# A change to a kernel

A Trainium2 kernel in Tile. Each change is traced through the code before it is run; then its result is given, and at the end why.

## The kernel

This version passes the check below. Parts that the changes do not touch are left out, as marked.

~~~python
from contextlib import ExitStack
import concourse.bass as bass
import concourse.tile as tile
from concourse import bass_isa, mybir
from concourse.masks import make_identity
from concourse._compat import with_exitstack
F32 = mybir.dt.float32
F32R = mybir.dt.float32r
BF16 = mybir.dt.bfloat16
I32 = mybir.dt.int32
I8 = mybir.dt.int8
I16 = mybir.dt.int16
AF = mybir.ActivationFunctionType
ALU = mybir.AluOpType
AX = mybir.AxisListType
PSUM = bass.MemoryType.PSUM
DRAM = bass.MemoryType.DRAM
# ... lines 18 to 23 stand in the diff
SLOPE2 = 0.2
ABSENT, PRESENT, FIRST = -127.0, 1.0, 2.0
CLAMP = 1.0
F_MAX = 30.0
W_MAX = 1.0e10
TINY = 1.0e-30
@with_exitstack
def fast_layers(
    ctx: ExitStack,
    tc: tile.TileContext,
    x_in: bass.AP,
    adj: bass.AP,
    w0: bass.AP,
    w_nb1T: bass.AP,
    b_nb1: bass.AP,
    w_line1T: bass.AP,
    b_line1: bass.AP,
    w2: bass.AP,
    a1: bass.AP,
    a2: bass.AP,
    w_self: bass.AP,
    b_self: bass.AP,
    w_nb3: bass.AP,
# ... lines 47 to 51 left out
):
    nc = tc.nc
    N, D = x_in.shape
    H, _, O = w2.shape
    NC = -(-N // R)
    NF = D // P
    O1 = O + 1
    last_rows = N - (NC - 1) * R
    assert last_rows <= TAIL and TAIL + last_rows <= R
    def rows(c):
        return min(R, N - c * R)
    def move(engine, dst, src):
        if dst.shape[0] == last_rows:
            cut = last_rows // 16 * 16
            engine.dma_start(dst[:cut], src[:cut])
            engine.dma_start(dst[cut:], src[cut:])
        else:
            engine.dma_start(dst, src)
    sizes = [4, 4, 4, 4, 3, 3]
    assert sum(sizes) == NC
    groups = [list(range(sum(sizes[:g]), sum(sizes[: g + 1]))) for g in range(len(sizes))]
    KMAX = max(sizes)
    WG = KMAX * R
# ... lines 75 to 85 stand in the diff
    nc.gpsimd.memset(ident1, 1.0)
    nc.vector.tensor_copy(ident1[:, :R], ident[:, :R])
    ones = const.tile([P, 1], F32, name="ones")
    nc.gpsimd.memset(ones, 1.0)
    eps = const.tile([P, 1], F32, name="eps")
    nc.gpsimd.memset(eps, EPS)
    deg = const.tile([P, NC], F32, name="deg")
    nc.gpsimd.memset(deg, 1.0)
    ind = const.tile([P, NC], F32, name="ind")
    nc.gpsimd.memset(ind, 0.0)
    signs = const.tile([P, NC, len(groups)], F32, name="signs")
    nc.gpsimd.memset(signs, 0.0)
    limit = const.tile([P, 1], F32, name="limit")
    nc.gpsimd.memset(limit, NEIGHBORS - 0.5)
    f12 = const.tile([P, NC, 2 * H], F32, name="f12")
    nc.gpsimd.memset(f12, 0.0)
    index = const.tile([P, NC], F32, name="index")
    nc.gpsimd.iota(
        index, pattern=[[R, NC]], base=0, channel_multiplier=1, allow_small_or_imprecise_dtypes=True
    )
    nc.gpsimd.iota(
        index[TAIL:, NC - 1 :],
        pattern=[[0, 1]],
        base=(NC - 1) * R,
# ... lines 110 to 112 left out
    def load_weight(pool, src, name, tag=None, k=NF):
        w = pool.tile([P, k, src.shape[1]], F32, name=name, tag=tag or name)
        for i in range(k):
            nc.sync.dma_start(w[:, i], src[i * P : (i + 1) * P, :])
        return w
    def load_row(pool, src, name, tag=None):
        t = pool.tile([P, D], F32, name=name, tag=tag or name)
        nc.sync.dma_start(t, bass.AP(tensor=src.tensor, offset=src.offset, ap=[[0, P], [1, D]]))
# ... lines 121 to 124 left out
    def norm(xc, n):
# ... lines 126 to 129 left out
        rs = small.tile([P, 1], F32, name="ln_rs")
# ... lines 131 to 137 left out
    def relu_T(hn, n):
        pt = ps.tile([P, NF, R], F32, name="hT_ps", tag="ps")
# ... lines 140 to 144 left out
    def staged(count, *stages):
        for step in range(count + max(lag for lag, _ in stages)):
            for lag, fn in stages:
                if 0 <= step - lag < count:
                    fn(step - lag)
    def dense(src, product_of, twice=True, more=()):
        kept = {}
        def size(c):
            return R if twice else rows(c)
        def load(c):
            kept[c] = load_x(src, c, twice=twice)
        def normalize(c):
            kept[c] = kept[c], norm(kept[c], size(c))
        def transpose(c):
            kept[c] = kept[c][0], relu_T(kept[c][1], size(c))
        def multiply(c):
            product_of(c, *kept.pop(c), size(c))
        return (0, load), (1, normalize), (2, transpose), (3, multiply), *more
# ... lines 163 to 176 left out
    def load_x(src, c, name="x", pool=None, bufs=6, twice=False):
        n = rows(c)
        t = (pool or common).tile([P, D], F32, name=name, bufs=bufs)
        if twice and c == NC - 1:
            nc.gpsimd.memset(t[:R], 0.0)
            move(nc.sync, t[TAIL : TAIL + n, :], src[c * R : c * R + n, :])
        move(nc.sync, t[:n], src[c * R : c * R + n, :])
        return t
    bias3 = dram.tile([1, D], F32, name="bias3")
    fused = [dram.tile([D, D], F32, name=f"fused{i}") for i in range(2)]
    with tc.tile_pool(name="pre", bufs=2) as pre:
        ws = [load_weight(pre, w_self, "ws")]
# ... lines 189 to 196 left out
        for i in range(2):
            wsT = pre.tile([P, NF, D], F32, name="wsT")
            for f in range(NF):
                pt = ps.tile([P, NF, P], F32, name="wsT_ps", tag="ps")
                for k in range(NF):
                    nc.tensor.transpose(pt[:, k, :], ws[i][:, f, k * P : (k + 1) * P], ident)
                nc.scalar.copy(wsT[:, :, f * P : (f + 1) * P], pt)
            wf = pre.tile([P, NF, D], F32, name="wf")
            for f in range(NF):
                po = ps.tile([P, D], F32, name="fused_ps", tag="ps")
                for k in range(NF):
                    nc.tensor.matmul(
                        po,
                        wsT[:, k, f * P : (f + 1) * P],
                        wc[:, i * NF + k, :],
                        start=(k == 0),
                        stop=(k == NF - 1),
                    )
                nc.vector.tensor_copy(wf[:, f, :], po)
            nc.gpsimd.dma_start(fused[i].rearrange("(k p) o -> p k o", p=P), wf)
        part = pre.tile([P, D], F32, name="part", bufs=1)
        nc.vector.tensor_scalar(part, wc[:, 0, :], bcol[:, 0:1], None, op0=ALU.mult)
        for k in range(1, 2 * NF):
            nc.vector.scalar_tensor_tensor(
                part, wc[:, k, :], bcol[:, k : k + 1], part, op0=ALU.mult, op1=ALU.add
            )
        pb = ps.tile([P, D], F32, name="bias3_ps", tag="ps")
# ... lines 224 to 230 stand in the diff
        g, k = where[m]
        v = vT[g][:n, k, cs[0] * R : (cs[-1] + 1) * R]
        return v.rearrange("p (c r) -> p c r", r=R)
    def by_chunk(t, cs):
        return t[:, : len(cs) * R].rearrange("p (c r) -> p c r", r=R)
    def matmuls(acc, parts, weight, k, m):
        q = 2 if m < NC - 1 else 1
        for i in range(q):
            nc.tensor.matmul(
                acc[:R],
                weight[:, k * R : (k + 1) * R],
                parts[:, i, :],
# ... lines 243 to 245 left out
    def aggregate(weight_of, parts, before, after, lead=2):
        units = [(g, m) for g in range(len(groups)) for m in range(NC)]
        weight, loaded, acc = {}, {}, {}
        def make(i):
            g, m = units[i]
            weight[i] = weight_of(m, groups[g])
        def multiply(i):
            g, m = units[i]
            cs = groups[g]
            if m == 0:
                for c in cs:
                    acc[c] = ps.tile([P, D], F32, name="acc", tag="ps")
            for k, c in enumerate(cs):
                matmuls(acc[c], parts[m], weight[i], k, m)
            del weight[i]
            if m == NC // 2:
                loaded.update((c, before(c)) for c in cs)
            if g and m < len(groups[g - 1]):
                c = groups[g - 1][m]
                after(c, acc.pop(c), loaded.pop(c))
        staged(len(units), (0, make), (lead, multiply))
        for c in groups[-1]:
            after(c, acc.pop(c), loaded.pop(c))
    x1 = dram.tile([N, D], F32, name="x1")
    x2 = dram.tile([N, D], F32, name="x2")
    x3 = dram.tile([N, D], F32, name="x3")
# ... lines 272 to 278 stand in the diff
        def product0(c, xc, hT, n):
            po = ps.tile([P, D], F32, name="h0_ps", tag="ps")
            product(po, hT, w0s, n)
            h0[c] = halves(ring, po, c)
        with tc.tile_pool(name="l0", bufs=2) as wk:
            units = [(g, m) for g in range(len(groups)) for m in range(NC)]
            tiles, acc, sums, xs = {}, {}, {}, {}
            def load0(i):
                g, m = units[i]
                if i == 2 * NC:
                    l1_weights.extend(
                        load_weight(weights, w, name, tag="w")
                        for w, name in ((w_nb1T, "wn"), (w_line1T, "wl"))
                    )
                cs, n, gw = groups[g], rows(m), width(groups[g])
                ai = wk.tile([R, WG], I32, name="ai", bufs=4)
                block = adj[m * R : m * R + n, cs[0] * R : cs[0] * R + gw]
                if m == NC - 1:
                    nc.gpsimd.memset(ai[:, :gw], 0)
                    move(nc.sync, ai[TAIL : TAIL + n, :gw], block)
                move(nc.sync, ai[:n, :gw], block)
                tiles[i] = ai
            def count0(i):
# ... lines 302 to 321 left out
                sign = wk.tile([R, WG], BF16, name="sign", bufs=1)
                nc.scalar.activation(
# ... lines 324 to 327 left out
                    scale=-1.0,
# ... lines 329 to 331 left out
            def multiply0(i):
                g, m = units[i]
                cs, n = groups[g], rows(m)
                K = len(cs)
                ar, ab = tiles.pop(i)
                if m == 0:
                    for c in cs:
                        acc[c] = ps.tile([P, D], F32, name="acc", tag="ps")
                    sums[g] = wk.tile([R, KMAX, NC], F32, name="sums")
# ... lines 341 to 345 left out
                pt = ps.tile([P, KMAX, P], F32, name="vT_ps", tag="ps")
# ... lines 347 to 365 left out
                for k, c in enumerate(cs):
                    n = rows(c)
                    xc = xs.pop(c)
                    r = common.tile([P, D], F32, name="y", tag="t", bufs=3)
                    if k % 2:
                        nc.vector.tensor_scalar(
                            r[:n],
                            acc.pop(c)[:n],
# ... lines 374 to 376 left out
                            op1=ALU.mult,
                        )
                    else:
                        nc.scalar.activation(
                            r[:n], acc.pop(c)[:n], AF.Relu, scale=nrm[:n, k : k + 1]
                        )
                    nc.gpsimd.tensor_tensor(xc[:n], xc[:n], r[:n], ALU.add)
                    move(nc.scalar, x1[c * R : c * R + n, :], xc[:n])
            def first_dense(lag, fn):
                return lag, lambda i: fn(i) if i < NC else None
            staged(
                len(units),
                (0, load0),
                *[first_dense(lag, fn) for lag, fn in dense(x_in, product0)],
# ... lines 391 to 397 stand in the diff
        h1 = {}
        g, k = where[NC - 1]
        move(nc.sync, vT[g][TAIL : TAIL + last_rows, k, :], vT[g][:last_rows, k, :])
        rdeg = const.tile([P, NC], F32, name="rdeg")
        nc.vector.tensor_scalar(rdeg, deg, 1.0, None, op0=ALU.max)
        nc.vector.reciprocal(rdeg, rdeg)
        rcnt = const.tile([P, NC], F32, name="rcnt")
        nc.vector.tensor_scalar(rcnt, deg, float(NEIGHBORS), 1.0, op0=ALU.min, op1=ALU.max)
        nc.vector.reciprocal(rcnt, rcnt)
        last = const.tile([P, NC], F32, name="last")
        nc.vector.tensor_reduce(last, signs, AX.X, ALU.add)
        nc.vector.tensor_scalar(last, last, float(N), 0.5, op0=ALU.add, op1=ALU.mult)
        lastr = wk.tile([R, NC * R], I16, name="lastr")
        for k in range(0, NC, KMAX):
            pt = ps.tile([P, KMAX * R], F32, name="last_ps", tag="ps")
            for c in range(k, min(NC, k + KMAX)):
                nc.tensor.transpose(
                    pt[:R, (c - k) * R : (c - k + 1) * R],
                    last[:R, c : c + 1].to_broadcast([R, R]),
                    ident[:R, :R],
                )
            w = (min(NC, k + KMAX) - k) * R
            nc.scalar.copy(lastr[:, k * R : k * R + w], pt[:R, :w])
        def product1(c, xc, hT, size):
# ... lines 422 to 425 left out
            po = ps.tile([P, D], F32, name="line_ps", tag="ps")
# ... lines 427 to 434 left out
        staged(NC, *dense(x1, product1))
        w2s = weights.tile([P, NF, H, O], F32, name="w2s", tag="w")
        for f in range(NF):
            nc.sync.dma_start(w2s[:, f], w2[:, f * P : (f + 1) * P, :].rearrange("h p o -> p h o"))
        def weight1(m, cs):
            kt = wk.tile([R, WG], F32R, name="kt", bufs=3)
            nc.vector.scalar_tensor_tensor(
                by_chunk(kt, cs),
                lastr[:, cs[0] * R : (cs[-1] + 1) * R].rearrange("p (c r) -> p c r", r=R),
                index[:R, m : m + 1],
                pattern(m, cs),
                op0=ALU.is_ge,
                op1=ALU.mult,
            )
            return kt
        def after1(c, acc, xc):
            n = rows(c)
            y = common.tile([P, D], F32, name="y", tag="t", bufs=3)
            nc.vector.scalar_tensor_tensor(
                y[:n], acc[:n], rcnt[:n, c : c + 1], bn[:n], op0=ALU.mult, op1=ALU.add
            )
            nc.vector.scalar_tensor_tensor(
                y[:n], y[:n], SLOPE1, y[:n], op0=ALU.mult, op1=ALU.max
# ... lines 458 to 488 stand in the diff
                nc.vector.tensor_reduce(f[:n, i, :], t[:n], AX.X, ALU.add)
            nc.vector.tensor_scalar(
                f12[:n, c, :],
                f[:n].rearrange("p i h -> p (i h)"),
                F_MAX + 1.0,
                -F_MAX - 1.0,
                op0=ALU.min,
# ... lines 496 to 621 stand in the diff
        )
        h3 = {}
        def product3(c, xc, hT, size):
            n = rows(c)
            pn = ps.tile([P, D], F32, name="nb3_ps", tag="ps")
            product(pn, hT, wn, size)
            h3[c] = halves(ring, pn, c)
            po = ps.tile([P, D], F32, name="self_ps", tag="ps")
            product(po, hT, ws, size)
            y = common.tile([P, D], F32, name="y", tag="t", bufs=3)
# ... lines 632 to 637 stand in the diff
            return kt
        def before3(c):
            return load_x(x3, c), load_x(s3, c, name="sc", pool=wk, bufs=4)
        def after3(c, acc, loaded):
            n = rows(c)
            xc, sc = loaded
            nc.vector.scalar_tensor_tensor(
                sc[:n], acc[:n], rdeg[:n, c : c + 1], sc[:n], op0=ALU.mult, op1=ALU.add
            )
            nc.vector.scalar_tensor_tensor(
                xc[:n], sc[:n], 0.0, xc[:n], op0=ALU.max, op1=ALU.add
            )
            move(nc.scalar, out[c * R : c * R + n, :], xc[:n])
        aggregate(weight3, h3, before3, after3)
@with_exitstack
def general_layers(
    ctx: ExitStack,
    tc: tile.TileContext,
    x_in: bass.AP,
    adj: bass.AP,
    w0: bass.AP,
    w_nb1T: bass.AP,
# ... lines 660 to 672 left out
):
    nc = tc.nc
    N, D = x_in.shape
    H, _, O = w2.shape
    NC = -(-N // P)
    GW = 512
    NF = D // P
    JPG = GW // P
    def rows(c):
        return min(P, N - c * P)
    groups = [
# ... lines 684 to 686 left out
    const = ctx.enter_context(tc.tile_pool(name="const", bufs=1))
    xpool = ctx.enter_context(tc.tile_pool(name="xpool", bufs=1))
    small = ctx.enter_context(tc.tile_pool(name="small", bufs=3))
    ident = const.tile([P, P], F32, name="ident")
# ... lines 691 to 693 left out
    ones = const.tile([P, P], F32, name="ones")
# ... lines 695 to 697 left out
    deg = const.tile([P, NC], F32, name="deg")
# ... lines 699 to 703 left out
    vT = [xpool.tile([P, len(cs), N], I8, name=f"vT{g}") for g, (_, _, cs) in enumerate(groups)]
    def load_weight(pool, src, name, k=NF):
        w = pool.tile([P, k, src.shape[1]], F32, name=name)
        nc.scalar.dma_start(w, src.rearrange("(k p) o -> p k o", p=P))
        return w
    def load_row(pool, src, name):
        t = pool.tile([P, D], F32, name=name)
        nc.scalar.dma_start(t, bass.AP(tensor=src.tensor, offset=src.offset, ap=[[0, P], [1, D]]))
        return t
    def norm_relu(c, dst):
# ... lines 714 to 720 left out
        rs = small.tile([P, 1], F32, name="ln_rs")
# ... lines 722 to 724 left out
    def transpose_rows(pool, psum, src, n, tag):
        pt = psum.tile([P, NF, P], F32, name=f"{tag}_ps", tag="tr")
# ... lines 727 to 731 left out
    def spread(psum, dst, col, cs):
        for k in range(0, len(cs), JPG):
            part = cs[k : k + JPG]
            pt = psum.tile([P, JPG * P], F32, name="spread_ps", tag="tr")
# ... lines 736 to 748 left out
    with tc.tile_pool(name="l0c", bufs=1) as cp, tc.tile_pool(name="l0w", bufs=2) as wk, tc.tile_pool(
        name="l0acc", bufs=1, space=PSUM
    ) as pacc, tc.tile_pool(name="l0ps", bufs=2, space=PSUM) as ps:
        w0s = load_weight(cp, w0, "w0s")
        for g, (g0, gw, cs) in enumerate(groups):
            sup = [pacc.tile([P, GW], F32, name=f"sup{f}") for f in range(NF)]
            part = wk.tile([P, GW], F32, name="part")
            for m in range(NC):
# ... lines 757 to 775 left out
                mask = wk.tile([P, GW], BF16, name="mask")
# ... lines 777 to 794 left out
                pt = ps.tile([P, JPG, P], BF16, name="vt_ps", tag="tr")
# ... lines 796 to 826 left out
                r = wk.tile([P, D], F32, name="r0")
# ... lines 828 to 830 left out
    nc.vector.tensor_scalar(rdeg, deg, 1.0, None, op0=ALU.max)
    nc.vector.reciprocal(rdeg, rdeg)
    empty = const.tile([P, NC], F32, name="empty")
    nc.vector.tensor_scalar(empty, deg, 0.5, None, op0=ALU.is_lt)
    filled = const.tile([P, NC], F32, name="filled")
    nc.vector.tensor_scalar(filled, deg, 0.5, None, op0=ALU.is_gt)
    def aggregate(wk, pacc, g, level, after=None):
        g0, gw, _ = groups[g]
        agg = [pacc.tile([P, GW], F32, name=f"agg{f}") for f in range(NF)]
        for m in range(NC):
            n = rows(m)
            src = vT[m // JPG][:n, m % JPG, g0 : g0 + gw]
            kt = wk.tile([P, GW], F32, name="kt", bufs=3)
            nc.vector.tensor_scalar(kt[:n, :gw], src, level, None, op0=ALU.is_ge)
            if after is not None:
                after(src)
            for f in range(NF):
                nc.tensor.matmul(
                    agg[f][:, :gw],
                    h[:n, m, f * P : (f + 1) * P],
                    kt[:n, :gw],
                    start=(m == 0),
                    stop=(m == NC - 1),
                )
        return agg
    def mean(wk, ps, agg, g, col):
        _, gw, cs = groups[g]
        rb = wk.tile([P, GW], F32, name="rb", bufs=1)
# ... lines 859 to 863 left out
    with tc.tile_pool(name="l1c", bufs=1) as cp, tc.tile_pool(name="l1w", bufs=2) as wk, tc.tile_pool(
        name="l1acc", bufs=1, space=PSUM
    ) as pacc, tc.tile_pool(name="l1ps", bufs=2, space=PSUM) as ps:
        wl = load_weight(cp, w_line1T, "wl")
        wn = load_weight(cp, w_nb1T, "wn")
# ... lines 869 to 871 left out
        nc.vector.tensor_scalar(rcnt, deg, float(NEIGHBORS), 1.0, op0=ALU.min, op1=ALU.max)
# ... lines 873 to 877 left out
        for g, (g0, gw, cs) in enumerate(groups):
# ... lines 879 to 902 left out
    O1 = O + 1
    with tc.tile_pool(name="l2c", bufs=1) as cp:
        wh = cp.tile([P, NC, H, O1], F32, name="wh")
# ... lines 906 to 908 left out
        f2 = cp.tile([P, NC, H], F32, name="f2")
# ... lines 910 to 914 left out
        with tc.tile_pool(name="l2p", bufs=1) as pp, tc.tile_pool(name="l2pw", bufs=2) as wk, tc.tile_pool(
            name="l2pps", bufs=2, space=PSUM
        ) as ps:
            w2s = pp.tile([P, NF, H, O], F32, name="w2s")
# ... lines 919 to 964 left out
        cuts = [round(i * NC / NG2) for i in range(NG2 + 1)]
        WMAX = max(b - a for a, b in zip(cuts, cuts[1:])) * P
        NPC = 2
# ... lines 968 to 970 left out
        with tc.tile_pool(name="l2w", bufs=1) as wk, tc.tile_pool(
            name="l2acc", bufs=2, space=PSUM
        ) as pacc, tc.tile_pool(name="l2ps", bufs=4, space=PSUM) as ps:
            def width(cs):
                return min(N, (cs[-1] + 1) * P) - cs[0] * P
            def pattern(m, c0, w):
                return vT[m // JPG][: rows(m), m % JPG, c0 * P : c0 * P + w]
# ... lines 978 to 1043 left out
            def finish(item, acc):
                c0, cs, hd = item
                w, K = width(cs), len(cs)
                ot = wk.tile([O1, WMAX], F32, name="ot")
                for p, lo, hi in pieces(w):
                    nc.scalar.copy(ot[:, lo:hi], acc[p][:, : hi - lo])
                u = wk.tile([P, K, O1], F32, name="u")
                for k in range(0, K, JPG):
                    part = cs[k : k + JPG]
                    pt = ps.tile([P, JPG, O1], F32, name="out_ps", tag="tr")
                    for j, c in enumerate(part):
                        n = rows(c)
                        nc.tensor.transpose(
                            pt[:n, j, :], ot[:, (k + j) * P : (k + j) * P + n], ident[:O1, :O1]
                        )
                        nc.vector.scalar_tensor_tensor(
                            u[:n, k + j, :],
                            whsum[:n, hd, :],
                            empty[:n, c : c + 1],
                            pt[:n, j, :],
                            op0=ALU.mult,
                            op1=ALU.add,
                        )
                rs = wk.tile([P, K, 1], F32, name="rs")
                y = wk.tile([P, K, O], F32, name="y")
                e = wk.tile([P, K, O], F32, name="e")
                th = wk.tile([P, K, O], F32, name="th")
                for k, q, n in runs(cs):
                    s = slice(k, k + q)
                    xs = x[:n, c0 + k : c0 + k + q, hd * O : (hd + 1) * O]
                    nc.vector.reciprocal(rs[:n, s], u[:n, s, O:O1])
                    nc.vector.tensor_tensor(
                        y[:n, s], u[:n, s, :O], rs[:n, s].to_broadcast([n, q, O]), ALU.mult
                    )
                    nc.vector.tensor_scalar(e[:n, s], y[:n, s], 0.0, None, op0=ALU.min)
                    nc.scalar.activation(th[:n, s], e[:n, s], AF.Tanh, scale=0.5)
                    nc.scalar.activation(e[:n, s], e[:n, s], AF.Exp)
                    nc.vector.scalar_tensor_tensor(
                        e[:n, s], e[:n, s], 1.0, th[:n, s], op0=ALU.add, op1=ALU.mult
                    )
                    nc.vector.scalar_tensor_tensor(
                        e[:n, s], y[:n, s], 0.0, e[:n, s], op0=ALU.max, op1=ALU.add
                    )
                    nc.gpsimd.tensor_tensor(xs, xs, e[:n, s], ALU.add)
# ... lines 1088 to 1112 left out
    with tc.tile_pool(name="l3h", bufs=1) as hp3, tc.tile_pool(name="l3c", bufs=1) as cp, tc.tile_pool(
        name="l3w", bufs=1
    ) as wk, tc.tile_pool(name="l3acc", bufs=1, space=PSUM) as pacc, tc.tile_pool(
# ... lines 1116 to 1118 left out
        ws = load_weight(cp, w_self, "ws")
        wn = load_weight(cp, w_nb3, "wn3")
# ... lines 1121 to 1128 left out
        for g, (g0, gw, cs) in enumerate(groups):
# ... lines 1130 to 1172 left out
    with tc.tile_pool(name="verdict", bufs=1) as pool:
        verdict = pool.tile([1, 1], I32, name="verdict")
# ... lines 1175 to 1184 left out
def kernel(**inputs):
# ... lines 1186 to 1189 left out
    arrays, args = {}, []
    for name in _INS:
# ... lines 1192 to 1194 left out
        args.append(
            nc.dram_tensor(f"in_{name}", a.shape, mybir.dt.from_np(a.dtype), kind="ExternalInput").ap()
        )
    shape = arrays["in_x"].shape
# ... lines 1199 to 1203 left out
~~~

## The check

Each version is built for the chip and then run in the instruction-level simulator with its race detector on. The run must end, and the outputs must be finite and agree with the reference within bounds. A version can fail by a data race, a semaphore race, a deadlock, NaN or inf, wrong values, a read of memory that it has not written, or a refusal by the build. The simulator fills memory that was never written with NaN and refuses most reads of bytes that still belong to an earlier tile. Tile gives a tile its slot at its first write; tiles of one tag take their slots in the order in which the code first writes them, while other ready work may be reordered; a deadlock over slots is found when the kernel is built.

## Change 1, to the kernel above

~~~diff
--- before.py
+++ after.py
@@ -18,6 +18,7 @@
 P = 128
 R = 126
 TAIL = 64
+RING = 14
 EPS = 1e-5
 NEIGHBORS = 64
 SLOPE1 = 0.01
@@ -75,11 +76,16 @@
     def width(cs):
         return min(N, (cs[-1] + 1) * R) - cs[0] * R
     const = ctx.enter_context(tc.tile_pool(name="const", bufs=1))
-    common = ctx.enter_context(tc.tile_pool(name="common", bufs=2))
     small = ctx.enter_context(tc.tile_pool(name="small", bufs=4))
     weights = ctx.enter_context(tc.tile_pool(name="weights", bufs=2))
     dram = ctx.enter_context(tc.tile_pool(name="dram", bufs=1, space=DRAM))
-    ps = ctx.enter_context(tc.tile_pool(name="ps", bufs=8, space=PSUM))
+    def open_front():
+        nonlocal front, common, ps
+        front = ctx.enter_context(ExitStack())
+        common = front.enter_context(tc.tile_pool(name="common", bufs=2, reuse_waits="tile"))
+        ps = front.enter_context(tc.tile_pool(name="ps", bufs=8, space=PSUM, reuse_waits="tile"))
+    front = common = ps = None
+    open_front()
     ident = const.tile([P, P], F32, name="ident")
     make_identity(nc, ident)
     ident1 = const.tile([P, P], BF16, name="ident1")
@@ -224,7 +230,7 @@
         nc.tensor.matmul(pb[:1], ones, part, start=True, stop=True)
         nc.vector.tensor_tensor(bc[:1], pb[:1], bc[:1], ALU.add)
         nc.gpsimd.dma_start(bias3, bc[:1])
-    vpool = ctx.enter_context(tc.tile_pool(name="vpool", bufs=1))
+    vpool = ctx.enter_context(tc.tile_pool(name="vpool", bufs=1, side="right"))
     vT = [vpool.tile([R, len(cs), NC * R], I8, name=f"vT{g}") for g, cs in enumerate(groups)]
     where = {c: (g, k) for g, cs in enumerate(groups) for k, c in enumerate(cs)}
     def pattern(m, cs, n=R):
@@ -272,7 +278,7 @@
     s3 = dram.tile([N, D], F32, name="s3")
     rT = dram.tile([H, NC * R], F32, name="rT")
     with ExitStack() as ring_ctx:
-        ring = ring_ctx.enter_context(tc.tile_pool(name="ring", bufs=NC - 1))
+        ring = ring_ctx.enter_context(tc.tile_pool(name="ring", bufs=NC - 1, side="right"))
         w0s = load_weight(weights, w0, "w0s", tag="w")
         h0 = {}
         l1_weights = []
@@ -391,7 +397,7 @@
                 (3, count0),
                 (4, multiply0),
             )
-        wk = ring_ctx.enter_context(tc.tile_pool(name="l1", bufs=1))
+        wk = ring_ctx.enter_context(tc.tile_pool(name="l1", bufs=1, side="right"))
         bl = load_row(wk, b_line1, "bl")
         bn = load_row(wk, b_nb1, "bn")
         wn, wl = l1_weights
@@ -458,31 +464,74 @@
             )
             nc.gpsimd.tensor_tensor(xc[:n], xc[:n], y[:n], ALU.add)
             move(nc.scalar, x2[c * R : c * R + n, :], xc[:n])
-        aggregate(weight1, h1, lambda c: load_x(x1, c), after1)
-    with tc.tile_pool(name="l2", bufs=1) as cp:
-        l2p = ExitStack()
-        pp = l2p.enter_context(tc.tile_pool(name="l2p", bufs=2))
-        wh = cp.tile([R, NC, H, O1], F32, name="wh")
-        nc.gpsimd.memset(wh[:, :, :, O:O1].rearrange("p c h o -> p c (h o)"), 1.0)
-        ef = cp.tile([R, NC, H], F32, name="ef")
-        eg = cp.tile([R, NC, H], F32, name="eg")
+        wmax = const.tile([P, 2], F32, name="wmax")
+        def before1(c):
+            if c == 2 * KMAX:
+                for i, op in enumerate((ALU.max, ALU.min)):
+                    nc.vector.tensor_reduce(
+                        wmax[:, i : i + 1], w2s.rearrange("p f h o -> p (f h o)"), AX.X, op
+                    )
+            return load_x(x1, c)
+        aggregate(weight1, h1, before1, after1)
+    HP = H // 2
+    W1 = 2 * O1
+    l2 = ExitStack()
+    wk = l2.enter_context(tc.tile_pool(name="l2", bufs=1, side="right"))
+    whd = dram.tile([NC * R, H * O1], F32, name="whd")
+    scales = wk.tile([R, HP, NC, 4], F32, name="scales")
+    u = wk.tile([R, NC, H], F32, name="u")
+    pairs = [(p, i) for p in range(HP) for i in range(NC // 2)]
+    tables = {}
+    built = {}
+    def build_product(p, i, parts):
+        raw = wk.tile([R, 2, 4, O1], F32, name="raw", bufs=2)
+        for k, src in parts:
+            q = src.shape[1] // 2
+            nc.gpsimd.tensor_tensor(
+                raw[:, k : k + q].rearrange("p m (h e) o -> p (m h) e o", e=2),
+                src.unsqueeze(2).to_broadcast([R, 2 * q, 2, O1]),
+                scales[:, p, 2 * i + k : 2 * i + k + q, :]
+                .rearrange("p m (h e) -> p (m h) e", e=2)
+                .unsqueeze(3)
+                .to_broadcast([R, 2 * q, 2, O1]),
+                ALU.mult,
+            )
+        built[p, i] = raw
+    def build_first(p, i):
+        t = wk.tile([R, 2, 4, 2, O1], F32R, name="table", bufs=RING)
+        nc.scalar.copy(
+            t[:, :, :, 0, :].rearrange("p m e o -> p (m e) o"),
+            built[p, i].rearrange("p m e o -> p (m e) o"),
+        )
+        tables[p, i] = t
+    def build_second(p, i, eng):
+        t = tables[p, i]
+        v = t.rearrange("p m e q o -> p (m e) q o")
+        eng.tensor_tensor(
+            v[:, :, 1, :],
+            built.pop((p, i)).rearrange("p m e o -> p (m e) o"),
+            v[:, :, 0, :].bitcast(F32),
+            ALU.subtract,
+        )
+        tables[p, i] = t.rearrange("p m e q o -> p m (e q o)")
+    with tc.tile_pool(name="l2p", bufs=2) as pp:
+        whs = [pp.tile([R, H, O1], F32, name=f"wh{i}", bufs=1) for i in range(4)]
+        for t in whs:
+            nc.gpsimd.memset(t, 1.0)
         ar = [load_row(pp, a, f"arow{i}") for i, a in enumerate((a1, a2))]
-        wmax = small.tile([P, 2], F32, name="wmax")
-        for i, op in enumerate((ALU.max, ALU.min)):
-            nc.vector.tensor_reduce(
-                wmax[:, i : i + 1], w2s.rearrange("p f h o -> p (f h o)"), AX.X, op
-            )
         def product2(c, xc, hT, n):
             po = ps.tile([P, D], F32, name="wh_ps", tag="ps")
             product(po, hT, w2s.rearrange("p f h o -> p f (h o)"), n)
-            nc.scalar.copy(wh[:n, c, :, :O], po[:n].rearrange("p (h o) -> p h o", h=H))
+            wh = whs[c % 4]
+            nc.scalar.copy(wh[:n, :, :O], po[:n].rearrange("p (h o) -> p h o", h=H))
+            nc.sync.dma_start(whd[c * R : (c + 1) * R, :], wh.rearrange("p h o -> p (h o)"))
             f = small.tile([P, 2, H], F32, name="f")
             for i in range(2):
-                t = pp.tile([R, H, O], F32, name="wh_a", bufs=4)
+                t = pp.tile([R, H, O], F32, name="wh_a", bufs=2)
                 eng = nc.gpsimd if i else nc.vector
                 eng.tensor_tensor(
                     t[:n],
-                    wh[:n, c, :, :O],
+                    wh[:n, :, :O],
                     ar[i][:n].rearrange("p (h o) -> p h o", h=H),
                     ALU.mult,
                 )
@@ -496,126 +545,297 @@
                 op1=ALU.max,
             )
         def row2(c):
-            n = rows(c)
             pf = ps.tile([P, R], F32, name="f_ps", tag="ps")
             nc.tensor.transpose(pf[:H], f12[:R, c, :H], ident[:R, :R])
             row = pp.tile([H, R], F32, name="row")
-            nc.scalar.copy(row, pf[:H])
+            nc.scalar.mul(row, pf[:H], -1.0)
             nc.scalar.dma_start(rT[:, c * R : (c + 1) * R], row)
-        staged(NC, *dense(x2, product2, False, [(5, row2)]))
-        nc.scalar.activation(ef, f12[:R, :, H:], AF.Exp)
-        nc.scalar.activation(eg, f12[:R, :, H:], AF.Exp, scale=SLOPE2)
-        bad = const.tile([P, 7], F32, name="bad")
-        nc.vector.tensor_reduce(bad[:, 0:1], ind, AX.X, ALU.add)
-        nc.vector.tensor_reduce(bad[:, 1:2], deg, AX.X, ALU.add)
-        nc.vector.tensor_tensor(bad[:, 0:1], bad[:, 0:1], bad[:, 1:2], ALU.subtract)
-        nc.vector.tensor_reduce(bad[:, 2:3], deg, AX.X, ALU.min)
-        nc.vector.tensor_scalar(bad[:, 2:3], bad[:, 2:3], 0.5, None, op0=ALU.is_lt)
-        for i, (op, over, sign) in enumerate(((ALU.max, ALU.is_gt, 1), (ALU.min, ALU.is_lt, -1))):
-            f = bad[:, 3 + i : 4 + i]
-            nc.vector.tensor_reduce(f, f12.rearrange("p c h -> p (c h)"), AX.X, op)
-            nc.vector.tensor_scalar(f, f, sign * F_MAX, None, op0=over)
-            nc.vector.tensor_scalar(
-                bad[:, 5 + i : 6 + i], wmax[:, i : i + 1], sign * W_MAX, None, op0=over
-            )
-        nc.vector.tensor_reduce(bad[:, 1:2], bad[:, 2:], AX.X, ALU.max)
-        pv = ps.tile([P, 2], F32, name="verdict_ps", tag="ps")
-        nc.tensor.matmul(pv[:1], ones, bad[:, 0:2], start=True, stop=True)
-        differ = small.tile([1, 2], F32, name="differ")
-        nc.vector.tensor_scalar(
-            differ[:, 0:1], pv[:1, 0:1], float(N - P * NC), None, op0=ALU.not_equal
+        def tables2(c):
+            if c % 2 == 0:
+                return
+            f2 = f12[:R, c - 1 : c + 1, H:].rearrange("p c (h e) -> p c h e", e=2)
+            for e, scale in ((slice(0, 4, 3), 1.0), (slice(1, 3), SLOPE2)):
+                nc.scalar.activation(
+                    scales[:, :, c - 1 : c + 1, e].rearrange("p h c e -> p c h e"),
+                    f2,
+                    AF.Exp,
+                    scale=scale,
+                )
+            build_product(0, c // 2, [(k, whs[(c - 1 + k) % 4][:, :2, :]) for k in range(2)])
+        def first2(c):
+            if c % 2:
+                build_first(0, c // 2)
+                build_second(0, c // 2, nc.gpsimd)
+        staged(
+            NC, *dense(x2, product2, False, [(5, row2), (5, tables2), (6, first2)])
         )
-        nc.vector.tensor_copy(differ[:, 1:2], pv[:1, 1:2])
-        nc.vector.tensor_tensor(verdict, differ[:, 0:1], differ[:, 1:2], ALU.add)
-        ws = load_weight(weights, fused[0], "wfs", tag="w")
-        wn = load_weight(weights, fused[1], "wfn", tag="w")
-        l2p.close()
-        l2w = ExitStack()
-        wk = l2w.enter_context(tc.tile_pool(name="l2w", bufs=2))
-        cuts = [round(i * NC / 3) for i in range(4)]
-        spans = [list(range(a, b)) for a, b in zip(cuts, cuts[1:])]
-        WM = max(len(cs) for cs in spans) * R
-        HALF = KMAX
-        def finish(cs, hd, acc):
+        nc.scalar.activation(u, f12[:R, :, :H], AF.Exp, scale=1.0 - SLOPE2)
+    ws = load_weight(weights, fused[0], "wfs", tag="w")
+    wn = load_weight(weights, fused[1], "wfn", tag="w")
+    front.close()
+    sizes2 = [6, 6, 5, 5]
+    assert sum(sizes2) == NC
+    spans = [list(range(sum(sizes2[:g]), sum(sizes2[: g + 1]))) for g in range(len(sizes2))]
+    SM = max(sizes2)
+    wide = [(p, cs) for p in range(HP) for cs in spans]
+    units = [(p, cs, e) for p, cs in wide for e in range(2)]
+    UNITS = len(units)
+    PIECE = 2
+    pieces = [
+        (t, k, cs[k : k + PIECE]) for t, (p, cs) in enumerate(wide) for k in range(0, len(cs), PIECE)
+    ]
+    blocks = [(j, g) for j in range(len(pieces)) for g in range(len(groups))]
+    with ExitStack() as stack:
+        at = stack.enter_context(tc.tile_pool(name="att", bufs=1, reuse_waits="tile"))
+        pe = stack.enter_context(tc.tile_pool(name="pe", bufs=3, space=PSUM, reuse_waits="tile"))
+        pg = stack.enter_context(tc.tile_pool(name="pg", bufs=1, space=PSUM, reuse_waits="tile"))
+        row, mask, block, acc, sums, whole, accg = {}, {}, {}, {}, {}, {}, {}
+        def load_rows(n):
+            p, cs, e = units[n]
+            W = len(cs) * R
+            row[n] = at.tile([R, SM * R], F32, name="rb", bufs=2)
+            src = rT[2 * p + e : 2 * p + e + 1, cs[0] * R : cs[0] * R + W]
+            nc.sync.dma_start(
+                row[n][:, :W],
+                bass.AP(tensor=src.tensor, offset=src.offset, ap=[[0, R], [1, W]]),
+            )
+        def make_mask(i):
+            n, m = divmod(i, NC)
+            p, cs, e = units[n]
+            q = rows(m)
+            mask[i] = at.tile([R, SM * R], F32R, name="mask", bufs=5)
+            nc.vector.scalar_tensor_tensor(
+                by_chunk(mask[i], cs)[:q],
+                by_chunk(row[n], cs)[:q],
+                f12[:q, m, H + 2 * p + e : H + 2 * p + e + 1],
+                pattern(m, cs, q),
+                op0=ALU.is_lt,
+                op1=ALU.mult,
+            )
+        def multiply(i):
+            n, m = divmod(i, NC)
+            p, cs, e = units[n]
+            q = rows(m)
+            if m == 0:
+                acc[n] = [
+                    pe.tile([P, 2, 512], F32, name="acc2") for _ in range(0, len(cs), 2)
+                ]
+            for k in range(len(cs)):
+                nc.tensor.matmul(
+                    acc[n][k // 2][:R, k % 2, : 2 * W1],
+                    mask[i][:q, k * R : (k + 1) * R],
+                    tables[p, m // 2][:q, m % 2, 2 * e * W1 : 2 * (e + 1) * W1],
+                    start=(m == 0),
+                    stop=(m == NC - 1),
+                )
+            del mask[i]
+        def evict(n):
+            p, cs, e = units[n]
+            t = at.tile([R, SM, 2, 2, O1], F32, name=f"sums{e}")
+            flat = t.rearrange("p c g q o -> p c g (q o)")
+            for k, c in enumerate(cs):
+                a = acc[n][k // 2]
+                nc.scalar.activation(
+                    flat[:, k, 0],
+                    a[:R, k % 2, e * W1 : (e + 1) * W1],
+                    AF.Copy,
+                    scale=u[:, c, 2 * p + e : 2 * p + e + 1],
+                )
+                if k % 2 or c == cs[-1]:
+                    nc.scalar.copy(
+                        flat[:, k - k % 2 : k + 1, 1],
+                        a[:R, : k % 2 + 1, (1 - e) * W1 : (2 - e) * W1],
+                    )
+            del acc[n]
+            sums[n] = t
+        def make_block(b):
+            j, g = blocks[b]
+            cs = pieces[j][2]
+            K = len(groups[g])
+            block[b] = at.tile([R, KMAX, PIECE * R], F32R, name="block", bufs=3)
+            nc.scalar.copy(
+                block[b][:, :K, : len(cs) * R], vT[g][:, :, cs[0] * R : (cs[-1] + 1) * R]
+            )
+        blocked = [0]
+        def multiply_adj(i):
+            j, m = divmod(i, NC)
+            t, k0, cs = pieces[j]
+            p, _ = wide[t]
+            q = rows(m)
+            g, gk = where[m]
+            b = j * len(groups) + g
+            while blocked[0] <= min(b + 2, len(blocks) - 1):
+                make_block(blocked[0])
+                blocked[0] += 1
+            if m == 0:
+                accg[j] = pg.tile([P, PIECE, 512], F32, name="accg")
+            for k in range(len(cs)):
+                nc.tensor.matmul(
+                    accg[j][:R, k, : 2 * W1],
+                    block[b][:q, gk, k * R : (k + 1) * R],
+                    tables[p, m // 2][:q, m % 2, W1 : 3 * W1],
+                    start=(m == 0),
+                    stop=(m == NC - 1),
+                )
+            if m == NC - 1:
+                if k0 == 0:
+                    whole[t] = at.tile([R, SM, 2, 2, O1], F32, name="whole")
+                nc.scalar.copy(
+                    whole[t].rearrange("p c h q o -> p c (h q o)")[:, k0 : k0 + len(cs)],
+                    accg.pop(j)[:R, : len(cs), : 2 * W1],
+                )
+        y, parts, xs, exps = {}, {}, {}, {}
+        def sum_up(t):
+            p, cs = wide[t]
+            y[t] = at.tile([R, SM, 2, O1], F32, name="y2")
+            parts[t] = [(k, min(3, len(cs) - k)) for k in range(0, len(cs), 3)]
+            for e in range(2):
+                s = sums[2 * t + e].rearrange("p c g q o -> p c g (q o)")
+                w = whole[t].rearrange("p c h q o -> p c h (q o)")
+                for k, q in parts[t]:
+                    v = slice(k, k + q)
+                    nc.gpsimd.tensor_tensor(s[:, v, 1], w[:, v, e], s[:, v, 1], ALU.subtract)
+            for e in range(2):
+                s = sums[2 * t + e].rearrange("p c g q o -> p c g (q o)")
+                for k, q in parts[t]:
+                    v = slice(k, k + q)
+                    nc.gpsimd.tensor_tensor(s[:, v, 0], s[:, v, 0], s[:, v, 1], ALU.add)
+            for e in range(2):
+                s = sums.pop(2 * t + e)
+                for k, q in parts[t]:
+                    v = slice(k, k + q)
+                    nc.gpsimd.tensor_tensor(y[t][:, v, e], s[:, v, 0, 0], s[:, v, 0, 1], ALU.add)
+            del whole[t]
+        def load_res(t):
+            p, cs = wide[t]
+            for k, q in parts[t]:
+                xs[t, k] = at.tile([R, 3, 2 * O], F32, name="xs2", bufs=2)
+                for dst, src in rows_of(x2, xs[t, k], p, cs, k, q):
+                    nc.sync.dma_start(dst, src)
+        def rows_of(x, tile_, p, cs, k, q):
+            full = sum(rows(c) == R for c in cs[k : k + q])
+            for i, w, n in ([(0, full, R)] if full else []) + [
+                (i, 1, rows(cs[k + i])) for i in range(full, q)
+            ]:
+                r0 = cs[k + i] * R
+                src = x[r0 : r0 + (w - 1) * R + n, 2 * p * O : 2 * (p + 1) * O]
+                yield tile_[:n, i : i + w], src.rearrange("(c r) o -> r c o", r=n)
+        def divide(t):
+            p, cs = wide[t]
             K = len(cs)
-            y = wk.tile([R, K, O], F32, name="y2")
-            for i, a in enumerate(acc):
-                part = cs[i * HALF : (i + 1) * HALF]
-                q = len(part)
-                ot = wk.tile([O1, HALF * R], F32, name="ot")
-                nc.scalar.copy(ot[:, : q * R], a[:O1, : q * R])
-                pt = ps.tile([P, HALF, O1], F32, name="out_ps", tag="ps")
-                for k in range(q):
-                    nc.tensor.transpose(pt[:R, k, :], ot[:, k * R : (k + 1) * R], ident[:O1, :O1])
-                rs = small.tile([R, HALF, 1], F32, name="rs2")
-                nc.vector.tensor_scalar(rs[:, :q], pt[:R, :q, O:O1], TINY, None, op0=ALU.max)
-                nc.vector.reciprocal(rs[:, :q], rs[:, :q])
-                nc.vector.tensor_tensor(
-                    y[:, i * HALF : i * HALF + q],
-                    pt[:R, :q, :O],
-                    rs[:, :q].to_broadcast([R, q, O]),
+            rs = at.tile([R, SM, 2, 1], F32, name="rs2", bufs=2)
+            nc.vector.tensor_scalar(rs[:, :K], y[t][:, :K, :, O:], TINY, None, op0=ALU.max)
+            nc.vector.reciprocal(rs[:, :K], rs[:, :K])
+            for k, q in parts[t]:
+                v = slice(k, k + q)
+                nc.gpsimd.tensor_tensor(
+                    y[t][:, v, :, :O],
+                    y[t][:, v, :, :O],
+                    rs[:, v].to_broadcast([R, q, 2, O]),
                     ALU.mult,
                 )
-            e = wk.tile([R, K, O], F32, name="e2")
-            nc.vector.tensor_scalar(e, y, 0.0, None, op0=ALU.min)
-            th = wk.tile([R, K, O], F32, name="th2")
-            nc.scalar.activation(th, e, AF.Tanh, scale=0.5)
-            nc.scalar.activation(e, e, AF.Exp)
-            nc.vector.scalar_tensor_tensor(e, e, 1.0, th, op0=ALU.add, op1=ALU.mult)
-            nc.vector.scalar_tensor_tensor(e, y, 0.0, e, op0=ALU.max, op1=ALU.add)
-            full = sum(rows(c) == R for c in cs)
-            for k, q, n in ([(0, full, R)] if full else []) + [
-                (k, 1, rows(cs[k])) for k in range(full, K)
-            ]:
-                r0 = cs[k] * R
-                xs = wk.tile([R, K, O], F32, name="xs2")
-                def at(x):
-                    return x[r0 : r0 + (q - 1) * R + n, hd * O : (hd + 1) * O].rearrange(
-                        "(c r) o -> r c o", r=n
-                    )
-                nc.sync.dma_start(xs[:n, :q], at(x2))
-                nc.gpsimd.tensor_tensor(xs[:n, :q], xs[:n, :q], e[:n, k : k + q], ALU.add)
-                nc.scalar.dma_start(at(x3), xs[:n, :q])
-        for cs in spans:
-            W = len(cs) * R
-            for hd in range(H):
-                rb = wk.tile([R, WM], F32, name="rb")
-                src = rT[hd : hd + 1, cs[0] * R : cs[0] * R + W]
-                nc.sync.dma_start(
-                    rb[:, :W],
-                    bass.AP(tensor=src.tensor, offset=src.offset, ap=[[0, R], [1, W]]),
-                )
-                nc.scalar.activation(rb[:, :W], rb[:, :W], AF.Exp, scale=1.0 - SLOPE2)
-                acc = [
-                    ps.tile([P, 512], F32, name="att", tag="ps")
-                    for _ in range(0, len(cs), HALF)
-                ]
-                for m in range(NC):
-                    n = rows(m)
-                    t = wk.tile([R, WM], F32, name="t2", bufs=5)
-                    nc.scalar.activation(
-                        t[:n, :W], rb[:n, :W], AF.Copy, scale=ef[:n, m, hd : hd + 1]
-                    )
-                    nc.vector.scalar_tensor_tensor(
-                        by_chunk(t, cs)[:n],
-                        by_chunk(t, cs)[:n],
-                        eg[:n, m, hd : hd + 1],
-                        pattern(m, cs, n),
-                        op0=ALU.max,
-                        op1=ALU.mult,
-                    )
-                    for i, a in enumerate(acc):
-                        lo, hi = i * HALF * R, min(W, (i + 1) * HALF * R)
-                        nc.tensor.matmul(
-                            a[:O1, : hi - lo],
-                            wh[:n, m, hd, :],
-                            t[:n, lo:hi],
-                            start=(m == 0),
-                            stop=(m == NC - 1),
-                        )
-                finish(cs, hd, acc)
-        l2w.close()
-    with tc.tile_pool(name="ring3", bufs=NC - 1) as ring, tc.tile_pool(name="l3", bufs=2) as wk:
+        def elu(t, part):
+            k, q = parts[t][part]
+            v = y[t][:, k : k + q, :, :O]
+            z = at.tile([R, 3, 2, O], F32, name="z2")
+            th = at.tile([R, 3, 2, O], F32, name="th2")
+            nc.scalar.activation(z[:, :q], v, AF.Relu, scale=-1.0)
+            nc.scalar.activation(v, v, AF.Relu)
+            nc.scalar.activation(th[:, :q], z[:, :q], AF.Tanh, scale=-0.5)
+            nc.scalar.activation(z[:, :q], z[:, :q], AF.Exp, scale=-1.0)
+            exps[t, k] = z, th
+        def store(t, part):
+            p, cs = wide[t]
+            k, q = parts[t][part]
+            z, th = exps.pop((t, k))
+            x = xs.pop((t, k))
+            nc.vector.scalar_tensor_tensor(
+                z[:, :q], z[:, :q], 1.0, th[:, :q], op0=ALU.add, op1=ALU.mult
+            )
+            v = x[:, :q].rearrange("p c (h o) -> p c h o", h=2)
+            nc.gpsimd.tensor_tensor(v, v, y[t][:, k : k + q, :, :O], ALU.add)
+            nc.gpsimd.tensor_tensor(v, v, z[:, :q], ALU.add)
+            for src, dst in rows_of(x3, x, p, cs, k, q):
+                nc.scalar.dma_start(dst, src)
+        plan = {}
+        def at_step(i, fn, *args):
+            plan.setdefault(i, []).append((fn, args))
+        def load_pair(p, i):
+            t = at.tile([R, 2, 2, O1], F32, name="whp", bufs=2)
+            src = whd[2 * i * R : 2 * (i + 1) * R, 2 * p * O1 : 2 * (p + 1) * O1]
+            nc.sync.dma_start(
+                t.rearrange("p m h o -> p m (h o)"), src.rearrange("(m r) o -> r m o", r=R)
+            )
+            built[p, i] = t
+        def product_of(p, i):
+            t = built.pop((p, i))
+            build_product(p, i, [(0, t.rearrange("p m h o -> p (m h) o"))])
+        for n in range(1, UNITS):
+            at_step(max(0, (n - 1) * NC + 3), load_rows, n)
+        for p in range(1, HP):
+            e0 = (2 * len(spans) * p - 1) * NC
+            spare = RING - NC // 2
+            for i in range(NC // 2):
+                free = e0 + 2 * (i - spare) + 2 if i >= spare else e0 - 4 * (spare - i)
+                at_step(free - 12, load_pair, p, i)
+                at_step(free - 3, product_of, p, i)
+                at_step(free + 1, build_first, p, i)
+                at_step(
+                    free + 2,
+                    build_second,
+                    p,
+                    i,
+                    nc.vector if i >= spare and (i - spare) % 2 else nc.gpsimd,
+                )
+        STEPS = UNITS * NC
+        for t in range(len(wide)):
+            e0 = 2 * NC * (t + 1)
+            for lag, fn, args in (
+                (1, sum_up, ()),
+                (10, load_res, ()),
+                (18, divide, ()),
+                (24, elu, (0,)),
+                (27, store, (0,)),
+                (28, elu, (1,)),
+                (31, store, (1,)),
+            ):
+                at_step(e0 + lag, fn, t, *args)
+        BURST, AHEAD, GAP = 9, 2, 2
+        per_unit = len(pieces) * NC // UNITS
+        done = [0]
+        held = [-GAP]
+        def fill(i, target):
+            while done[0] < min(target, len(pieces) * NC) and i >= held[0] + GAP:
+                multiply_adj(done[0])
+                done[0] += 1
+                if done[0] % NC == 0:
+                    held[0] = i
+        LEAD = 4
+        load_rows(0)
+        for i in range(LEAD):
+            make_mask(i)
+        fill(0, BURST + AHEAD)
+        for i in range(STEPS):
+            for fn, args in plan.pop(i, ()):
+                fn(*args)
+            if i + LEAD < STEPS:
+                make_mask(i + LEAD)
+            multiply(i)
+            n, m = divmod(i, NC)
+            base = per_unit * n + AHEAD + BURST
+            fill(i, base + (per_unit - BURST) * (m + 1) // NC)
+            if m == NC - 1:
+                evict(n)
+                fill(i + GAP, base + per_unit)
+        for i in sorted(plan):
+            for fn, args in plan[i]:
+                fn(*args)
+    l2.close()
+    open_front()
+    with (
+        tc.tile_pool(name="ring3", bufs=NC - 1, side="right", reuse_waits="tile") as ring,
+        tc.tile_pool(name="l3", bufs=2, side="right", reuse_waits="tile") as wk,
+    ):
         b3 = wk.tile([P, D], F32, name="b3", bufs=1)
         nc.sync.dma_start(
             b3, bass.AP(tensor=bias3.tensor, offset=bias3.offset, ap=[[0, P], [1, D]])
@@ -632,6 +852,28 @@
             nc.vector.tensor_tensor(y[:n], po[:n], b3[:n], ALU.add)
             move(nc.scalar, s3[c * R : c * R + n, :], y[:n])
         staged(NC, *dense(x3, product3))
+        bad = const.tile([P, 7], F32, name="bad")
+        nc.vector.tensor_reduce(bad[:, 0:1], ind, AX.X, ALU.add)
+        nc.vector.tensor_reduce(bad[:, 1:2], deg, AX.X, ALU.add)
+        nc.vector.tensor_tensor(bad[:, 0:1], bad[:, 0:1], bad[:, 1:2], ALU.subtract)
+        nc.vector.tensor_reduce(bad[:, 2:3], deg, AX.X, ALU.min)
+        nc.vector.tensor_scalar(bad[:, 2:3], bad[:, 2:3], 0.5, None, op0=ALU.is_lt)
+        for i, (op, over, sign) in enumerate(((ALU.max, ALU.is_gt, 1), (ALU.min, ALU.is_lt, -1))):
+            f = bad[:, 3 + i : 4 + i]
+            nc.vector.tensor_reduce(f, f12.rearrange("p c h -> p (c h)"), AX.X, op)
+            nc.vector.tensor_scalar(f, f, sign * F_MAX, None, op0=over)
+            nc.vector.tensor_scalar(
+                bad[:, 5 + i : 6 + i], wmax[:, i : i + 1], sign * W_MAX, None, op0=over
+            )
+        nc.vector.tensor_reduce(bad[:, 1:2], bad[:, 2:], AX.X, ALU.max)
+        pv = ps.tile([P, 2], F32, name="verdict_ps", tag="ps")
+        nc.tensor.matmul(pv[:1], ones, bad[:, 0:2], start=True, stop=True)
+        differ = small.tile([1, 2], F32, name="differ")
+        nc.vector.tensor_scalar(
+            differ[:, 0:1], pv[:1, 0:1], float(N - P * NC), None, op0=ALU.not_equal
+        )
+        nc.vector.tensor_copy(differ[:, 1:2], pv[:1, 1:2])
+        nc.vector.tensor_tensor(verdict, differ[:, 0:1], differ[:, 1:2], ALU.add)
         def weight3(m, cs):
             kt = wk.tile([R, WG], F32R, name="kt3", bufs=3)
             nc.vector.tensor_copy(by_chunk(kt, cs), pattern(m, cs))
~~~

### Trace

1. Hunks in order.
 - RING=14 is added.
 - `open_front` wraps `common` and `ps` in an ExitStack.
 - `vpool`, `ring` and `l1` go to `side="right"`.
 - The `wmax` reduction moves into `before1`.
 - Layer 2 is rewritten: DRAM `whd`; right pool `l2` with `scales`, `u`, `raw` (2) and `table` (14); `whs` (4 tiles); `tables2`, `first2`; pools `att`, `pe` (3 × 2 banks) and `pg` (1 × 2 banks); and a step plan.
 - `front` is reopened for layer 3.
 - The verdict block moves after layer 3's dense stage.

2. Constants. `sizes` sums to NC = 22 and KMAX = 4. `sizes2` = 6+6+5+5 = 22 and SM = 6. Each head pair has 4 spans, 8 units and 12 pieces, so `per_unit` is 12·22/8 = 33. This agrees with two units per span against three pieces of 22.

3. PSUM. `acc2` is [P,2,512] F32, two banks, times 3 is six; `accg` takes two. That is all 8 banks, and `front.close()` gives back the old 8 before these open. Each matmul writes 2·W1 = 4·O1 columns inside one 512-column bank. A unit takes 3 `acc2` tiles (5 or 6 chunks, two each), and `evict(n)` is emitted before `multiply` of unit n+1, so three slots suffice. Closed.

4. Pool nesting. Right side: vpool, then ring and l1 (closed with `ring_ctx`), then `l2`, closed by `l2.close()` before the layer 3 pools. Left side: const, small, weights, front, then `l2p` inside it, closed before `front.close()`. The order is a stack on both sides.

5. `whs` rotation. In one step `product2` handles c = s−3 and `tables2` handles s−5, reading chunks s−6 and s−5. Chunk s−2, which reuses the buffer of s−6, comes a step later. `memset(t, 1.0)` supplies the ones column and the rows that the 62-or-fewer-row last chunk leaves. `whd` is therefore written in full before `load_pair` reads it.

6. Table layout. `scales` has four entries per chunk and pair. Index 0 and index 3 (`slice(0, 4, 3)`) take exp(f2) for heads 0 and 1; 1 and 2 take exp(0.2·f2). Unit e multiplies columns 2e·W1 to 2(e+1)·W1, so e=0 sees indices 0,1 and e=1 sees 2,3. `evict` scales the piece at e·W1 (index 0 or 3) by `u`, and takes (1−e)·W1 (index 1 or 2) unscaled. `accg` uses W1 to 3·W1, indices 1 and 2. `sum_up` forms whole − masked, adds the scaled positive part, then adds the high and low halves. The algebra holds if `scales[:, p, c, e]` belongs to pair p and chunk c.

7. Does the write put it there? The input is `f12[:R, c - 1 : c + 1, H:].rearrange("p c (h e) -> p c h e", e=2)`: dims (126, chunk 2, pair HP, 2). The output is `scales[:, :, c - 1 : c + 1, e].rearrange("p h c e -> p c h e")`. `scales` is [R, HP, NC, 4], so the slice is (126, pair HP, chunk 2, 2). The input walks chunk outer, pair inner. ACTIVATE pairs elements in walk order.

8. H is not printed, so HP is not known. With HP = 2 the shapes agree and nothing can object. The loops `for p in range(1, HP)` indicate several pairs.

9. Who reads the result? `build_product` takes `scales[:, p, 2 * i + k : 2 * i + k + q, :]` as pair p, chunk 2i+k. For p=0, i=0, k=1 it multiplies chunk 1's rows by `scales[:, 0, 1, :]`. Nothing rewrites `scales` later. Numerator and denominator share the factor per source, so a wrong one would not cancel across sources: the attention weights would be wrong. f12 is clamped to ±31, so exp stays finite, and TINY guards the division.

10. Table ring. Pair 1 with i=3 is tile 14 and reuses the slot of (0,0). e0 = 154, free = 156, so `build_first` is emitted at step 157. `multiply` read (0,0) at 154 and 155. The adjacency stream reached 242 at step 153 through `fill(i + GAP, ...)`, which set `held` to 155, so its reads of (0,0) come from `fill` at 157, after the plan entry. Is that a cycle? `build_first` waits on those matmuls; they need block 66 (made earlier, two ahead), tables of pair 0, and `accg` emptied by a copy emitted earlier. None waits on `build_first`, and other ready work may be reordered. It closes as a delay.

11. `raw` (2 slots): for i ≥ 3, product i+2 is emitted one step before `build_second(i)`, but that second half needs only its own table and raw. `whp` likewise waits only on products whose loads already landed. `block` holds b to b+2, three tiles for three slots.

12. Epilogue. `sums`, `whole` and `y2` have one slot each. `sum_up(t)` at e0+1 precedes the next `evict` of the same parity at e0+21, and `whole[t+1]` begins after another 22 adjacency steps. `xs2`: load at +10, stores at +27 and +31, next load at +54. `z2` and `th2`: +24, +27, +28, +31. All close.

13. Engines. Pool touches only SBUF (`build_product`, `sum_up`, `divide`, `store`), as the Trainium skill's PSUM page requires of GpSimd; PSUM is emptied by ScalarE. `row2` stores −f1 and the mask compares −f1 < f2, as intended. The moved verdict block reads `wmax`, written in `before1` at c = 8.

14. Space. The total depends on D, which is not printed; it cannot be formed.

15. Weighing. The likely fault is the rearrange in `tables2`, if it exchanges pair and chunk. Then, if the shapes agree or are not compared, the outcome is finite wrong attention weights; if they differ and are compared, a build refusal comes first. No printed line shows such a comparison, and such a fault would be silent for HP = 2. The forecast is wrong values, with a refusal next.

Verdict before the run: it gives wrong values (chance of passing: 4 in 100).

### Result

The version read memory that it had not written, or went out of bounds.

~~~text
RuntimeError: Attempt to read data for sbuf tensor xs2_10194 (id: 1869) accessed memory that's potentially conflicting with
  - xs2_9584 (line 712, id: 1765)
~~~

## Trying a fix

The message says a read of `xs2_10194` touches bytes still held by `xs2_9584`, an earlier tile of the two-slot tag; line 712, given for the earlier tile, is the `at.tile` call in `load_res`. For the span ending in chunk 21, the part (3, 2) holds one full chunk and one of at most 62 rows. `rows_of` loads `tile_[:n, i : i + w]`, so rows n to 125 of that last chunk are never written. `store` then adds over `x[:, :q]`, all 126 rows; the old `finish` stopped at `xs[:n, :q]`. Every byte that these adds read has to be written first: one memset before the loads does it without splitting both adds. The rearrange quoted in step 7 is left.

~~~diff
--- before.py
+++ after.py
@@ -711,4 +711,6 @@
             for k, q in parts[t]:
                 xs[t, k] = at.tile([R, 3, 2 * O], F32, name="xs2", bufs=2)
+                if NC - 1 in cs[k : k + q]:
+                    nc.gpsimd.memset(xs[t, k][:, :q], 0.0)
                 for dst, src in rows_of(x2, xs[t, k], p, cs, k, q):
                     nc.sync.dma_start(dst, src)
~~~

The memset writes all q chunks before the row loads overwrite their part, so both adds in `store` read only the new tile; the DMA out still takes n rows. It waits only on stores emitted a span earlier, and adds no space. The remaining risk is a fault that the stopped run hid: the order of pair and chunk in `scales`, or layer 3. Chance of passing: 76 in 100.

The patched version passed the check.

The pass confirms the unwritten rows as the refused read; the patched version was not run on a chip. The memset writes those rows, which ends the refusal, but it changes no row that reaches `x3`, so it only quiets the check. It also makes this part's loads wait for Pool. Zeroing the last column alone would do. Change 1 has `rearrange("p h c e -> p c h e")` in `tables2`, which the patch leaves.

## Why change 1 failed

The rule, from the check: most reads of bytes that still belong to an earlier tile are refused. The message does not name the reading instruction; in the code, the first add of `store` is the first read of the unwritten rows. On a chip (not run) the stale sums would stay in their own partitions, and the store moves only `tile_[:n, ...]`, so they never reach `x3`: only the checker objects. The earlier kernel was protected by `xs[:n, :q]`.

The trace in hindsight. Step 12 went wrong. It followed `xs2` only by plan steps (+10, +27, +31, +54) and closed it, assuming that each load fills its tile. Setting `tile_[:n, i : i + w]` against `v = x[:, :q]` would have shown the gap.

Steps 7, 8, 9 and 15 rested on the `scales` rearrange, and step 15 called it the likely fault. The patch does not touch that line and the patched version passes, so the predicted failure did not follow. The rearrange `"p h c e -> p c h e"` turns the slice (126, pair HP, chunk 2, 2) into (126, chunk 2, pair HP, 2), which walks like the input. So nothing is exchanged, whatever HP is.

Step 5 credited the memset with the rows below the last chunk. Chunk 21 uses `whs[1]`, so those rows hold chunk 17's values. They are legal because `whs` stays one tile, while `xs2` is a new tile each time.

To carry over. For each new tile of a rotating tag, compare the bytes written to that tile with the bytes each reader takes. A row bound such as `[:n]` dropped from an operand, with a short last chunk, is one way to open a gap; slot timing alone does not show it.
